# A change to a kernel

A Trainium2 kernel in raw Bass. Each change is traced through the code before it is run; then its result is given, and at the end why.

## The inputs

The reference program's inputs, by name, type and shape:

~~~text
x: float32 [32, 256, 512]
ctx_512: float32 [32, 256, 256]
L0_xattn_Wq: float32 [512, 512]
L0_xattn_bq: float32 [512]
L0_xattn_Wk: float32 [256, 512]
L0_xattn_bk: float32 [512]
L0_xattn_Wv: float32 [256, 512]
L0_xattn_bv: float32 [512]
L0_xattn_gamma: float32 [512]
L0_xattn_beta: float32 [512]
L1_xattn_Wq: float32 [512, 512]
L1_xattn_bq: float32 [512]
L1_xattn_Wk: float32 [256, 512]
L1_xattn_bk: float32 [512]
L1_xattn_Wv: float32 [256, 512]
L1_xattn_bv: float32 [512]
L1_xattn_Wo: float32 [512, 512]
L1_xattn_bo: float32 [512]
~~~

## The kernel

This version passes the check below. Parts that the changes do not touch are left out, as marked.

~~~python
from contextlib import ExitStack
import concourse.bass as bass
from concourse import mybir
F32 = mybir.dt.float32
F32R = mybir.dt.float32r
ALU = mybir.AluOpType
ACT = mybir.ActivationFunctionType
AX_X = mybir.AxisListType.X
P = 128
BANKS = 8
LOWEST = -3.4028235e38
EPS = 1e-6
FRONT = {"xT", "cT", "rb", "y", "s0", "rs", "wc", "pr"}
def tiles(name, n):
    return [(name, k) for k in range(n)]
STEADY = (tiles("xT", 4) + tiles("cT", 2) + tiles("y", 2) + tiles("nT", 4) + tiles("rb", 1) + tiles("s0", 2)
# ... lines 17 to 21 left out
PREP1C = [("u1", 0), ("wvo", 0), ("bo1", 0), ("wvo", 1)]
PREP_BANKS = (7, 0, 1, 2, 3, 4, 5, 6, 7) + (0, 1, 2, 3, 4, 5) + (6, 7, 2, 3, 6) + (3, 6, 4, 7)
def place_banks():
    bank, turn = {}, 0
# ... lines 26 to 33 left out
BANK = place_banks()
def front_only(order):
    return [t for t in order if t[0] in FRONT]
def insert_after(order, tile, extra):
    at = order.index(tile) + 1
    return order[:at] + extra + order[at:]
FIRST = insert_after(insert_after(insert_after(front_only(STEADY), ("y", 1), PREP1A), ("s0", 1), PREP1B),
# ... lines 41 to 43 left out
BANK["late", 2], BANK["late", 3] = 0, 1
# ... lines 45 to 47 left out
class Iteration:
    def __init__(self, pairs, known, j=None):
        self.pairs, self.known, self.j = pairs, known, j
        self.front = j is not None or known < pairs
        self.back = j is not None or known > 0
        self.parity = known % 2
        self.before_last, self.last = j is None and known == pairs - 1, j is None and known == pairs
    def times(self, per, plus):
        return self.known * per + plus if self.j is None else self.j * (2 * per) + (self.known * per + plus)
    def loads(self):
        n = 16 * (self.known // 2 + 1)
        return n if self.j is None else self.j * 16 + n
    def next_loads(self):
        n = 16 * ((self.known + 1) // 2 + 1)
        return n if self.j is None else self.j * 16 + n
    @property
    def more(self):
        return self.j is not None or self.known < self.pairs - 1
    def fill(self, tile):
        b = BANK[tile]
        def upto(order, end):
            return sum(1 for t in order[:end] if BANK[t] == b)
        if self.j is None and self.known == 0:
            return upto(FIRST, FIRST.index(tile) + 1)
        first, steady = upto(FIRST, len(FIRST)), upto(STEADY, len(STEADY))
        if self.last:
            before = first + (self.known - 2) * steady + upto(BEFORE_LAST, len(BEFORE_LAST))
            return before + upto(LAST, LAST.index(tile) + 1)
        return self.times(steady, first - steady + upto(STEADY, STEADY.index(tile) + 1))
def two_cross_attentions(nc, x, ctx, wq0, bq0, wk0, bk0, wv0, bv0, gamma, beta,
                         wq1, bq1, wk1, bk1, wv1, bv1, wo1, bo1, out):
    S, T, D = x.shape
    M, C = ctx.shape[1:]
    PAIRS = S // 2
    KD, KC = D // P, C // P
    J = 2 * T // P
    RT, RM = T // P, M // P
    SCALE = float(D) ** -0.5
    assert (T, M, D, C) == (256, 256, 512, 256) and wq0.shape == (D, D)
# ... lines 87 to 89 left out
    with ExitStack() as whole:
        def sb(name, shape, dt=F32, scope=whole):
            return scope.enter_context(nc.sbuf_tensor(name, shape, dt))
        def pair(name, shape, scope=whole):
            return sb(name + "_hi", shape, F32R, scope), sb(name + "_lo", shape, F32R, scope)
        def sem(name):
            return whole.enter_context(nc.semaphore(name))
# ... lines 97 to 116 left out
        E0 = sb("e0", [P, 2, RM, T])
# ... lines 118 to 126 left out
        neg0, sum0, rinv0 = (sb(n, [P, J]) for n in ("neg0", "sum0", "rinv0"))
# ... lines 128 to 130 left out
        var_eps = sb("var_eps", [P, J])
        rstd = sb("rstd", [P, J])
        waited = sb("waited", [P, 2])
        minus_half = sb("minus_half", [P, J])
# ... lines 135 to 142 left out
        W = pair("w", [P, 2, RM, T])
        WC = pair("wc", [P, 2, KC, T])
        CT, CN = [CT_even, CT_odd], [CN_even, CN_odd]
        with ExitStack() as stage1:
            wq1_sb = sb("wq1_sb", [P, KD, D], scope=stage1)
            wqT1 = sb("wqT1", [P, KD, D], scope=stage1)
            wk1_sb = sb("wk1_sb", [P, KC, D], scope=stage1)
            wkT1 = sb("wkT1", [P, KD, C], scope=stage1)
            wv1_sb = sb("wv1_sb", [P, KC, D], scope=stage1)
            wvT1 = sb("wvT1", [P, KD, C], scope=stage1)
            wo1_sb = sb("wo1_sb", [P, KD, D], scope=stage1)
            bo1_b = sb("bo1_b", [P, D], scope=stage1)
            bq0_b = sb("bq0_b", [P, D], scope=stage1)
            bk0_b = sb("bk0_b", [P, D], scope=stage1)
            bq1_b = sb("bq1_b", [P, D], scope=stage1)
            bk1_b = sb("bk1_b", [P, D], scope=stage1)
            betaq = sb("betaq", [P, KD], scope=stage1)
            dots = [sb(f"dots{n}", [P, KD + KC + 1], scope=stage1) for n in range(2)]
        NT = pair("nT", [P, KD, J * P])
        Y1 = pair("y1", [P, KC, J * P])
        PT = pair("pt", [P, 2, RM, T])
        PC = pair("pc", [P, 2, KC, T])
        E1 = sb("e1", [P, 2, RT, M])
        R = sb("r", [P, J, D])
        filled = [sem(f"filled{b}") for b in range(BANKS)]
        emptied = [sem(f"emptied{b}") for b in range(BANKS)]
        x_loaded = [sem("x_even_loaded"), sem("x_odd_loaded")]
        ctx_loaded = sem("ctx_loaded")
        last_stored = sem("last_stored")
        ROWS = 4
        rows_in_or_stored = sem("rows_in_or_stored")
        wq0_loaded = [sem(f"wq0_block{k}_loaded") for k in range(KD)]
        loaded = {n: sem(f"{n}_loaded") for n in
                  ("wk0", "wv0", "rows0", "rows1", "cols", "wq1", "wk1", "wv1", "wo1")}
        ident_ready, consts_ready, zeroed = sem("ident_ready"), sem("consts_ready"), sem("zeroed")
        wv0_hi, wv0_ready, gscale_ready = sem("wv0_rounded"), sem("wv0_ready"), sem("gscale_ready")
        dots_ready, u_ready, c_ready = sem("dots_ready"), sem("u_ready"), sem("c_ready")
# ... lines 180 to 186 stand in the diff
        bias_ready, x_biased = sem("bias_ready"), sem("x_biased")
        stats_ready, mv_ready = sem("stats_ready"), sem("mv_ready")
        var_ready, rstd_ready, n_ready = sem("var_ready"), sem("rstd_ready"), sem("n_ready")
        prod_ready, r1_ready = sem("prod_ready"), sem("r1_ready")
        negmx1_ready, neg1_ready, rinv1_ready = sem("negmx1_ready"), sem("neg1_ready"), sem("rinv1_ready")
        scaled_ready, resid_ready = sem("scaled_ready"), sem("resid_ready")
        block = whole.enter_context(nc.Block())
        def at(tile):
            return psum[BANK[tile]]
        def wait_filled(eng, it, name, k=0):
            eng.wait_ge(filled[BANK[name, k]], it.fill((name, k)))
# ... lines 198 to 203 stand in the diff
            iteration(Iteration(PAIRS, 0))
            with eng.Fori(0, (PAIRS - 2) // 2) as j:
                iteration(Iteration(PAIRS, 1, j))
                iteration(Iteration(PAIRS, 2, j))
            iteration(Iteration(PAIRS, PAIRS - 1))
            iteration(Iteration(PAIRS, PAIRS))
        @block.sync
        def _(sp):
            def known_early(it, value):
                if it.j is not None:
                    sp.compute_val(value)
                return value
            def rows_of(t, start):
                return t[bass.ds(start, J * P), :].rearrange("(j p) d -> p j d", p=P)
            def by_partition(v):
                return v.rearrange("(k p) -> p k", p=P)
            for k in range(KD):
                sp.dma_start(wq0_sb[:, k, :], wq0[k * P:(k + 1) * P, :]).then_inc(wq0_loaded[k], 16)
            sp.dma_start(wk0_sb[:], wk0.rearrange("(k p) e -> p k e", p=P)).then_inc(loaded["wk0"], 16)
            for t, v in ((bq0_b, bq0), (bk0_b, bk0)):
                sp.dma_start(t[:], v.partition_broadcast(P)).then_inc(loaded["rows0"], 16)
            sp.dma_start(XN[0][:], rows_of(x_rows, 0)).then_inc(x_loaded[0], 16)
            sp.dma_start(ctxn[:], rows_of(ctx_rows, 0)).then_inc(ctx_loaded, 16)
            sp.dma_start(wv0_sb[:], wv0.rearrange("(k p) e -> p k e", p=P)).then_inc(loaded["wv0"], 16)
            for t, v in ((bv0_b, bv0), (gamma_b, gamma), (beta_b, beta), (bo1_b, bo1)):
                sp.dma_start(t[:], v.partition_broadcast(P)).then_inc(rows_in_or_stored, 16)
            sp.dma_start(wq1_sb[:], wq1.rearrange("(k p) e -> p k e", p=P)).then_inc(loaded["wq1"], 16)
            for t, v in ((bq1_b, bq1), (bk1_b, bk1)):
                sp.dma_start(t[:], v.partition_broadcast(P)).then_inc(loaded["rows1"], 16)
            with nc.allow_non_contiguous_dma("two vectors, one element per partition"):
                for t, v in ((gamma_col, gamma), (bv1_col, bv1)):
                    sp.dma_start(t[:], by_partition(v)).then_inc(loaded["cols"], 16)
            sp.dma_start(wk1_sb[:], wk1.rearrange("(k p) e -> p k e", p=P)).then_inc(loaded["wk1"], 16)
            sp.dma_start(wv1_sb[:], wv1.rearrange("(k p) e -> p k e", p=P)).then_inc(loaded["wv1"], 16)
            sp.dma_start(wo1_sb[:], wo1.rearrange("(k p) e -> p k e", p=P)).then_inc(loaded["wo1"], 16)
            def iteration(it):
                if it.more:
# ... lines 241 to 243 left out
                if it.back and not it.last:
# ... lines 245 to 247 left out
                if it.more:
                    if it.back:
                        sp.wait_ge(n_ready, n_made)
                    sp.dma_start(XN[1 - it.parity][:], rows_of(x_rows, upcoming))\
                        .then_inc(x_loaded[1 - it.parity], 16)
                    sp.wait_ge(filled[BANK["cT", KC - 1]], cT_filled)
                    sp.wait_ge(cn_lo, cn_cut)
                    sp.dma_start(ctxn[:], rows_of(ctx_rows, upcoming)).then_inc(ctx_loaded, 16)
                if it.back and not it.before_last and not it.last:
                    for j in range(J):
                        sp.wait_ge(emptied[BANK["out", j]], out_made[j])
                    sp.dma_start(rows_of(out_rows, finished), R[:]).then_inc(rows_in_or_stored, 16)
                if it.last:
                    for j in range(J):
                        wait_emptied(sp, *((it, "late", j) if j in LATE else (before_last, "out", j)))
# ... lines 263 to 271 left out
        def _(pe):
            def begin(it, name, k=0):
                n = it.fill((name, k))
                if it.j is not None or n > 1:
                    pe.wait_ge(emptied[BANK[name, k]], n - 1)
                return at((name, k))
            def end(mm, name, k=0):
                mm.then_inc(filled[BANK[name, k]], 1)
# ... lines 280 to 285 left out
            def transposes(it, name, k, blocks):
                dst = begin(it, name, k)
                for n, src in enumerate(blocks):
# ... lines 289 to 313 left out
            def prepare0(it):
                pe.wait_ge(ident_ready, 2)
                for k in range(KD):
                    pe.wait_ge(wq0_loaded[k], 16)
                    for e in range(KD):
                        mm = pe.transpose(at(("wqT0", e))[:, k * P:(k + 1) * P], wq0_sb[:, k, e * P:(e + 1) * P],
# ... lines 320 to 336 left out
            def prepare1c(it):
                pe.wait_ge(u_ready, 2)
                spread(it, "u1", terms[1])
# ... lines 340 to 358 left out
            def transpose_n(it):
                pe.wait_ge(n_ready, it.times(J, 0))
# ... lines 361 to 375 left out
            def scores0(it):
# ... lines 377 to 379 left out
                for c in range(KC):
                    wait_emptied(pe, it, "cT", c)
                for b in range(2):
                    dst = begin(it, "s0", b)
                    for mt in range(RM):
                        m0 = b * M + mt * P
                        part = dst[:, mt * T:(mt + 1) * T]
                        terms = []
                        for c in range(KC):
                            terms += passes([h[:, c, m0:m0 + P] for h in ct],
                                            [h[:, c, b * T:(b + 1) * T] for h in Y])
                        mm = product(part, terms)
                    end(mm, "s0", b)
            def scores1(it):
                ct = CT[1 - it.parity]
                for c in range(KC):
                    wait_emptied(pe, it, "y1", c)
                for b in range(2):
                    dst = begin(it, "s1", b)
                    for tt in range(RT):
                        t0 = b * T + tt * P
                        terms = []
                        for c in range(KC):
                            terms += passes([h[:, c, t0:t0 + P] for h in Y1],
                                            [h[:, c, b * M:(b + 1) * M] for h in ct])
                        mm = product(dst[:, tt * M:(tt + 1) * M], terms)
                    end(mm, "s1", b)
            def weigh(it, name, b, cn, probs):
                dst = begin(it, name, b)
                for ct in range(KC):
                    terms = []
                    for mt in range(RM):
                        terms += passes([h[:, b * RM + mt, ct * P:(ct + 1) * P] for h in cn],
                                        [h[:, b, mt, :] for h in probs])
# ... lines 414 to 420 stand in the diff
            def row_sums(it):
                pe.wait_ge(w_lo_added, it.times(1, 1))
                dst = begin(it, "rs")
                end(product(dst[:], [(ones_r[:], W[0][:, :, mt, :]) for mt in range(RM)] + [(ones_r[:], w_lo_sum)]),
                    "rs")
            def transpose_probs(it, b):
                wait_emptied(pe, it, "s1", b)
                transposes(it, "pt", b, [E1[:, b, tt, mt * P:(mt + 1) * P] for mt in range(RM) for tt in range(RT)])
            def apply(it, name, j, source, left, right):
                b, tt = divmod(j, RT)
                if tt == 0:
                    wait_emptied(pe, before_last if name == "late" else it, source, b)
                dst = begin(it, name, j)
                terms = []
                for ct in range(KC):
                    terms += passes([h[:, b, ct, tt * P:(tt + 1) * P] for h in left], [h[:, ct, :] for h in right])
                end(product(dst[:], terms), name, j)
            def iteration(it):
                begin_it = it.j is None and it.known == 0
                if begin_it:
                    prepare0(it)
                if it.front:
                    transpose_inputs(it)
                    project(it, "y", "xT", WQK[0], XT)
                if begin_it:
                    prepare1a(it)
                if it.back:
                    transpose_n(it)
                if it.front:
                    spread_r0(it)
                    scores0(it)
                if begin_it:
                    prepare1b(it)
                if it.back:
# ... lines 455 to 457 left out
                if it.front:
# ... lines 459 to 461 left out
                if it.back:
# ... lines 463 to 465 left out
                if it.front:
# ... lines 467 to 470 left out
                if it.back:
                    transpose_probs(it, 0)
                    transpose_probs(it, 1)
                for b in range(2):
                    if it.front:
                        apply(it, "pr", 2 + b, "wc", WC, WV0)
                    if it.back:
# ... lines 478 to 481 left out
                if it.back:
                    for j in range(LATE[0] if it.before_last else J):
# ... lines 484 to 488 left out
        def _(act):
            def round_bank(it, name, k, dst, bias=None):
                wait_filled(act, it, name, k)
                if bias is not None:
                    i = act.activation(dst, at((name, k))[:], ACT.Identity, bias=bias)
                else:
                    i = act.activation(dst, at((name, k))[:], ACT.Copy)
                i.then_inc(hi[name] if name in hi else prep_hi, 1)
            def copy_bank(it, name, k, dst):
                wait_filled(act, it, name, k)
                act.activation(dst, at((name, k))[:], ACT.Copy).then_inc(emptied[BANK[name, k]], 1)
            def two(t, g):
                return t[:, 2 * g:2 * g + 2, :].rearrange("p k c -> p (k c)")
            def round_weights(it, L, k, scale):
                g, h = divmod(k, 2)
                wait_filled(act, it, f"wqk{L}", g)
                act.activation(WQK[L][0][:, k, :], at((f"wqk{L}", g))[:, h * C:(h + 1) * C], ACT.Copy,
                               scale=scale).then_inc(prep_hi, 1)
            def prepare0(it):
                for e in (0, 2):
                    copy_bank(it, "wqT0", e, wqT0[:, e, :])
                copy_bank(it, "wkT0", 0, two(wkT0, 0))
                for k in range(KD):
                    round_weights(it, 0, k, SCALE)
                copy_bank(it, "u0", 0, u_b[0][:])
                act.wait_ge(c_ready, 1)
            def prepare1a(it):
                for e in range(KD):
                    copy_bank(it, "wqT1", e, wqT1[:, e, :])
                for g in range(2):
                    copy_bank(it, "wkT1", g, two(wkT1, g))
            def prepare1b(it):
                for g in range(2):
                    copy_bank(it, "wvT1", g, two(wvT1, g))
                act.wait_ge(gscale_ready, 1)
                for k in range(KD):
                    round_weights(it, 1, k, gscale[:, k:k + 1])
            def cut_v0(it):
                act.wait_ge(loaded["wv0"], 16)
                act.activation(WV0[0][:], wv0_sb[:], ACT.Copy).then_inc(wv0_hi, 1)
            def prepare1c(it):
                copy_bank(it, "u1", 0, u_b[1][:])
                act.wait_ge(c_ready, 2)
                for c in range(KC):
# ... lines 533 to 551 stand in the diff
                    for tt in range(RT):
                        q = b * RT + tt
                        act.wait_ge(neg1_ready, it.times(J, q + 1 - J))
                        e = act.activation(E1[:, b, tt, :], at(("s1", b))[:, tt * M:(tt + 1) * M], ACT.Exp,
                                           bias=neg1[:, q:q + 1], accum_out=sum1[:, q:q + 1])
                    e.then_inc(emptied[BANK["s1", b]], 1)
# ... lines 558 to 566 stand in the diff
                act.wait_ge(r1_ready, it.times(J, 0))
                act.activation(r1s[:], r1[:], ACT.Identity, bias=ccol[1][:, KC:KC + 1]).then_inc(r1s_ready, 1)
            def next_row_terms0(it):
                for j in range(J):
                    act.wait_ge(xprod_ready, it.times(J, j + 1))
                    act.activation(xprod[:, j, :], xprod[:, j, :], ACT.Copy,
                                   accum_out=r0[:, j:j + 1]).then_inc(r0_ready, 1)
                act.wait_ge(r0_ready, it.times(J, 2 * J))
                act.activation(r0s[:], r0[:], ACT.Identity, bias=ccol[0][:, KC:KC + 1]).then_inc(r0s_ready, 1)
            def halves(t, b):
                return t[:, b].rearrange("p k t -> p (k t)")
            def iteration(it):
                begin_it = it.j is None and it.known == 0
                if begin_it:
                    prepare0(it)
                if it.front:
                    for k in range(KD):
                        round_bank(it, "xT", k, XT[0][:, k, :])
                    for c in range(KC):
                        round_bank(it, "cT", c, CT[it.parity][0][:, c, :])
                    act.wait_ge(ctx_loaded, it.times(16, 16))
                    act.activation(CN[it.parity][0][:], ctxn[:], ACT.Copy).then_inc(hi["cn"], 1)
# ... lines 589 to 595 stand in the diff
                if begin_it:
                    prepare1a(it)
                if it.back:
                    for k in range(KD):
# ... lines 600 to 608 stand in the diff
                    prepare1b(it)
                if it.back:
                    for c in range(KC):
                        round_bank(it, "y1", c, Y1[0][:, c, :], bias=ccol[1][:, c:c + 1])
                if it.front:
                    if begin_it:
                        act.wait_ge(rows_in_or_stored, 16 * ROWS)
                    for b in range(2):
                        round_bank(it, "wc", b, halves(WC[0], b))
                        bias_of_rows(it, b)
                    for j in range(2, J):
                        bias_of_rows(it, j)
# ... lines 621 to 634 stand in the diff
            counted = {"prep": 0, "dots": 0}
            def low(it, name, k, dst, high, bias=None, per=0, back=0):
                dve.wait_ge(hi[name], it.times(per, k + 1 - back * per))
                src = at((name, k))[:]
                if bias is not None:
                    i = dve.scalar_tensor_tensor(dst, src, bias, high.bitcast(F32), ALU.add, ALU.subtract)
                else:
                    i = dve.tensor_tensor(dst, src, high.bitcast(F32), ALU.subtract)
                i.then_inc(emptied[BANK[name, k]], 1)
            def low_weights(it, name, k, parts, bank_parts, scales):
                counted["prep"] += len(parts)
                dve.wait_ge(prep_hi, counted["prep"])
                for (high, lo), src, scale in zip(parts, bank_parts, scales):
                    i = dve.scalar_tensor_tensor(lo, src, scale, high.bitcast(F32), ALU.mult, ALU.subtract)
                i.then_inc(emptied[BANK[name, k]], 1)
            def low_wqk(it, L, scale_of):
                for g in range(KD // 2):
                    bank = at((f"wqk{L}", g))
                    low_weights(it, f"wqk{L}", g, [[h[:, 2 * g + n, :] for h in WQK[L]] for n in range(2)],
                                [bank[:, n * C:(n + 1) * C] for n in range(2)],
                                [scale_of(2 * g + n) for n in range(2)])
            def dot(dst, a, b):
                n = counted["dots"]
                counted["dots"] += 1
                if n >= J:
                    dve.wait_ge(dots_ready, n - J + 1)
                i = dve.tensor_tensor_reduce(N[:, n % J, :], a, b, 1.0, 0.0, ALU.mult, ALU.add, dst)
                i.then_inc(dots_ready, 1)
            def dots_done():
                dve.wait_ge(dots_ready, counted["dots"])
            def wq_bk(L, wq, bk):
                for k in range(KD):
                    dot(dots[L][:, k:k + 1], wq[:, k, :], bk[:])
            def wk_bq(L, wk, bq, bk):
                for c in range(KC):
# ... lines 670 to 672 left out
                dve.tensor_scalar(ccol[L], dots[L][:, KD:], SCALE, None, ALU.mult).then_inc(c_ready, 1)
            def prepare0(it):
                for e in (1, 3):
                    wait_filled(dve, it, "wqT0", e)
                    dve.tensor_copy(wqT0[:, e, :], at(("wqT0", e))[:]).then_inc(emptied[BANK["wqT0", e]], 1)
                wait_filled(dve, it, "wkT0", 1)
                dve.tensor_copy(wkT0[:, 2:4, :].rearrange("p k c -> p (k c)"), at(("wkT0", 1))[:])\
                   .then_inc(emptied[BANK["wkT0", 1]], 1)
# ... lines 681 to 687 left out
                dve.tensor_scalar(terms[0][:, :KD], dots[0][:, :KD], SCALE, None, ALU.mult).then_inc(u_ready, 1)
                low_wqk(it, 0, lambda k: SCALE)
            def prepare1a(it):
                dve.wait_ge(loaded["cols"], 16 * 2)
                dve.tensor_scalar(gscale[:], gamma_col[:], SCALE, None, ALU.mult).then_inc(gscale_ready, 1)
                dve.wait_ge(rows_in_or_stored, 16 * ROWS)
                dve.tensor_tensor(bo1_b[:], bo1_b[:], beta_b[:], ALU.add).then_inc(beta_added, 1)
            def cut_v0(it):
                dve.wait_ge(wv0_hi, 1)
                dve.tensor_tensor(WV0[1][:], wv0_sb[:], WV0[0][:].bitcast(F32), ALU.subtract).then_inc(wv0_ready, 1)
            def row_terms1(it):
# ... lines 699 to 703 left out
                dve.tensor_tensor(terms[1][:, :KD], dots[1][:, :KD], gscale[:], ALU.mult).then_inc(u_ready, 1)
                wait_filled(dve, it, "q1")
                dve.tensor_tensor(bq1_b[:], at(("q1", 0))[:], bq1_b[:], ALU.add).then_inc(emptied[BANK["q1", 0]], 1)
# ... lines 707 to 710 left out
                    dot(betaq[:, e:e + 1], wqT1[:, e, :], beta_b[:])
                dots_done()
            def prepare1b(it):
                low_wqk(it, 1, lambda k: gscale[:, k:k + 1])
            def column_terms1(it):
                wait_emptied(dve, it, "q1")
                dve.wait_ge(loaded["wk1"], 16)
                wk_bq(1, wk1_sb, bq1_b, bk1_b)
            def finish_beta(it):
                dve.wait_ge(beta_added, 1)
                wait_filled(dve, it, "bo1")
                dve.tensor_tensor(beta_b[:], at(("bo1", 0))[:], bo1_b[:], ALU.add)\
                   .then_inc(emptied[BANK["bo1", 0]], 1)
            def prepare1c(it):
                for c in range(KC):
                    low_weights(it, "wvo", c, [[h[:, c, :] for h in WVO]], [at(("wvo", c))[:]], [1.0])
            def first_row_terms0():
                dve.wait_ge(x_loaded[0], 16)
                wait_emptied(dve, Iteration(PAIRS, 0), "u0")
                for j in range(J):
                    if j:
                        dve.wait_ge(r0_ready, j)
                    dve.tensor_tensor_reduce(RB[:], XN[0][:, j, :], u_b[0][:], 1.0, 0.0, ALU.mult,
                                             ALU.add, r0[:, j:j + 1]).then_inc(r0_ready, 1)
                dve.wait_ge(r0_ready, J)
                dve.tensor_scalar(r0s[:], r0[:], ccol[0][:, KC:KC + 1], None, ALU.add).then_inc(r0s_ready, 1)
            def maxima0(it):
                for b in range(2):
                    if b == 0:
                        wait_emptied(dve, it, "rb")
                    wait_filled(dve, it, "s0", b)
                    dve.memset(waited[:, b:b + 1], 0.0)
                    for mt in range(RM):
                        q = b * RM + mt
# ... lines 745 to 751 stand in the diff
                    wait_filled(dve, it, "s1", b)
                    q = slice(b * RT, (b + 1) * RT)
                    dve.tensor_reduce(negmx1[:, q], at(("s1", b))[:].rearrange("p (t m) -> p t m", t=RT), AX_X,
                                      ALU.max, negate=True).then_inc(negmx1_ready, 1)
                    dve.wait_ge(negmx1_ready, it.times(2, b - 1))
                    for q in range(b * RT, (b + 1) * RT):
                        dve.tensor_scalar(neg1[:, q:q + 1], negmx1[:, q:q + 1], r1s[:, q:q + 1], r1s[:, q:q + 1],
                                          ALU.subtract, ALU.add).then_inc(neg1_ready, 1)
            def normalise0(it):
                for b in range(2):
                    dve.wait_ge(exp0_ready, it.times(2, b + 1))
                    q = slice(b * RM, (b + 1) * RM)
                    dve.reciprocal(rinv0[:, q], sum0[:, q]).then_inc(rinv0_ready, 1)
# ... lines 765 to 774 stand in the diff
                r = residual_of(pair_of or it)
                dve.scalar_tensor_tensor(r[:, j, :], at((name, j))[:], rinv1[:, j:j + 1], r[:, j, :],
                                         ALU.mult, ALU.add).then_inc(emptied[BANK[name, j]], 1)
            def norm_and_output(it):
                xn = XN[it.parity]
                def add(j):
                    wait_filled(dve, it, "pr", j)
                    dve.wait_ge(x_biased, it.times(J, j + 1))
                    dve.tensor_tensor(xn[:, j, :], at(("pr", j))[:], xn[:, j, :], ALU.add)\
                       .then_inc(emptied[BANK["pr", j]], 1)
                def statistics(j):
                    wait_emptied(dve, it, "pr", j)
                    dve.bn_stats(stats[:, j, :], xn[:, j, :]).then_inc(stats_ready, 1)
                def aggregate(b):
                    for j in range(b * RT, (b + 1) * RT):
                        dve.bn_aggr(mv[:, j, :], stats[:, j, :]).then_inc(mv_ready, 1)
                    dve.wait_ge(mv_ready, it.times(J, (b + 1) * RT))
                    q = slice(b * RT, (b + 1) * RT)
                    dve.tensor_scalar(var_eps[:, q], mv[:, q, 1], EPS, None, ALU.add).then_inc(var_ready, 1)
                def normalise(j):
                    dve.wait_ge(rstd_ready, it.times(2, j // RT + 1))
                    dve.tensor_scalar(N[:, j, :], xn[:, j, :], mv[:, j, 0:1], rstd[:, j:j + 1], ALU.subtract,
                                      ALU.mult).then_inc(n_ready, 1)
                def cut_pc(b):
                    low(it, "pc", b, halves(PC[1], b), halves(PC[0], b), per=2, back=1)
                def cut_pt(b):
                    low(it, "pt", b, halves(PT[1], b), halves(PT[0], b), per=2, back=1)
                if it.front:
                    add(0)
                    statistics(0)
                    add(1)
                if it.back:
                    cut_pt(0)
                    cut_pt(1)
                if it.front:
                    statistics(1)
                if it.back:
# ... lines 812 to 815 left out
                if it.front:
                    dve.wait_ge(stats_ready, it.times(J, RT))
# ... lines 818 to 820 left out
                if it.back:
                    cut_pc(0)
                if it.front:
                    if it.back:
# ... lines 825 to 830 left out
                if it.before_last:
                    dve.wait_ge(stats_ready, it.times(J, J))
                    aggregate(1)
                if it.back:
                    cut_pc(1)
                if it.before_last:
                    normalise(2)
                    normalise(3)
                if it.back:
                    dve.wait_ge(rinv1_ready, it.times(1, 0))
                    output(it, 0)
                    if it.front and not it.before_last:
                        dve.wait_ge(stats_ready, it.times(J, J))
                    output(it, 1)
                if it.front and not it.before_last:
                    if not it.back:
                        dve.wait_ge(stats_ready, it.times(J, J))
                    aggregate(1)
                    if not it.back:
                        finish_beta(it)
                if it.back and not it.before_last:
                    output(it, 2)
                if it.front and not it.before_last:
                    normalise(2)
                    normalise(3)
                if it.back and not it.before_last:
# ... lines 857 to 859 left out
            def iteration(it):
                begin_it = it.j is None and it.known == 0
                if begin_it:
                    prepare0(it)
                if it.front:
# ... lines 865 to 875 left out
                if it.back:
                    for k in range(KD):
                        low(it, "nT", k, NT[1][:, k, :], NT[0][:, k, :], per=KD, back=1)
                if it.front:
# ... lines 880 to 882 left out
                if it.front:
# ... lines 884 to 886 left out
                if it.back:
                    for c in range(KC):
                        low(it, "y1", c, Y1[1][:, c, :], Y1[0][:, c, :], bias=ccol[1][:, c:c + 1], per=KC, back=1)
                if it.front:
                    wait_filled(dve, it, "rs")
                    for j in range(J):
                        q = slice(j * P, (j + 1) * P)
                        i = dve.tensor_tensor_reduce(halves(E0, 0)[:, q], at(("rs", 0))[:, q], ident[:], 1.0, 0.0,
                                                     ALU.mult, ALU.add, rs[:, j:j + 1])
                    i.then_inc(emptied[BANK["rs", 0]], 1)
                    for b in range(2):
                        low(it, "wc", b, halves(WC[1], b), halves(WC[0], b), per=2)
                if begin_it:
                    prepare1b(it)
                    column_terms1(it)
                if it.last:
                    output(it, 2, "late", before_last)
                if it.back:
                    maxima1(it)
                if it.last:
                    output(it, 3, "late", before_last)
                norm_and_output(it)
                if begin_it:
                    prepare1c(it)
            run(dve, iteration)
        @block.gpsimd
        def _(pool):
            pool.memset(ones_r[:].bitcast(F32), 1.0).then_inc(consts_ready, 1)
            pool.memset(ident[:], 0.0).then_inc(ident_ready, 1)
            pool.wait_ge(ident_ready, 1)
            pool.affine_select(out=ident[:], in_=ident[:], compare_op=ALU.not_equal, fill=1.0, base=0,
                               pattern=[[-1, P]], channel_multiplier=1).then_inc(ident_ready, 1)
            pool.memset(minus_half[:], -0.5).then_inc(consts_ready, 1)
            pool.wait_ge(consts_ready, 2)
            def cut_ctx(it):
                pool.wait_ge(hi["cn"], it.times(1, 1))
                pool.tensor_tensor(CN[it.parity][1][:], ctxn[:], CN[it.parity][0][:].bitcast(F32), ALU.subtract)\
                    .then_inc(cn_lo, 1)
            def bv_wo():
                pool.wait_ge(loaded["wo1"], 16)
                pool.wait_ge(loaded["cols"], 16 * 2)
                pool.wait_ge(u_ready, 2)
                pool.tensor_tensor(wq1_sb[:], wo1_sb[:], bv1_col[:].unsqueeze(2).to_broadcast([P, KD, D]), ALU.mult)\
                    .then_inc(bvwo_ready, 1)
                for half in (2, 1):
# ... lines 932 to 947 stand in the diff
                    wait_emptied(pool, it, "u0")
                wait_filled(pool, it, "y", KC - 1)
                pool.wait_ge(x_loaded[1 - it.parity], it.next_loads())
                for j in range(J):
# ... lines 952 to 958 stand in the diff
                xn = XN[it.parity]
                for j in range(J):
                    pool.wait_ge(bias_ready, it.times(J, j + 1))
                    pool.tensor_tensor(xn[:, j, :], bias[j], xn[:, j, :], ALU.add).then_inc(x_biased, 1)
            def scale_n(it):
                if not it.last:
                    pool.wait_ge(rows_in_or_stored, it.times(16, 16 * (ROWS - 1)))
                r = residual_of(it)
                for j in range(J):
                    pool.wait_ge(n_ready, it.times(J, j + 1 - J))
                    pool.tensor_tensor(r[:, j, :], N[:, j, :], gamma_b[:], ALU.mult).then_inc(scaled_ready, 1)
            def add_beta(it, blocks):
                r = residual_of(it)
                for j in blocks:
                    pool.wait_ge(scaled_ready, it.times(J, j + 1 - J))
# ... lines 974 to 1003 stand in the diff
            run(pool, guarded)
_INS = ['x', 'ctx_512', 'L0_xattn_Wq', 'L0_xattn_bq', 'L0_xattn_Wk', 'L0_xattn_bk', 'L0_xattn_Wv', 'L0_xattn_bv',
        'L0_xattn_gamma', 'L0_xattn_beta', 'L1_xattn_Wq', 'L1_xattn_bq', 'L1_xattn_Wk', 'L1_xattn_bk',
        'L1_xattn_Wv', 'L1_xattn_bv', 'L1_xattn_Wo', 'L1_xattn_bo']
def kernel(**inputs):
    import numpy as _np
    import concourse.bacc as _bacc
    from concourse import mybir as _mybir
    from concourse.bass_utils import run_bass_kernel_spmd as _run
    nc = _bacc.Bacc("TRN2", target_bir_lowering=False, num_devices=1)
    arrays, args = {}, []
    for name in _INS:
        a = _np.ascontiguousarray(inputs[name])
        arrays[f"in_{name}_dram"] = a
        args.append(nc.dram_tensor(f"in_{name}_dram", a.shape, _mybir.dt.from_np(a.dtype), kind="ExternalInput").ap())
    args.append(nc.dram_tensor("out_0_dram", inputs['x'].shape, _mybir.dt.float32, kind="ExternalOutput").ap())
    two_cross_attentions(nc, *args)
    r = _run(nc, [arrays], core_ids=[0])
    return r.results[0]["out_0_dram"]
~~~

## The check

Each version is built for the chip and then run in the instruction-level simulator with its race detector on. The run must end, and the outputs must be finite and agree with the reference within bounds. A version can fail by a data race, a semaphore race, a deadlock, NaN or inf, wrong values, a read of memory that it has not written, or a refusal by the build. The simulator fills memory that was never written with NaN and refuses most reads of bytes that still belong to an earlier tile.

## Change 1, to the kernel above

~~~diff
--- before.py
+++ after.py
@@ -180,7 +180,7 @@
         bvwo_ready, beta_added = sem("bvwo_ready"), sem("beta_added_to_bo")
         prep_hi = sem("prep_hi")
         hi = {n: sem(f"{n}_hi_ready") for n in ("xT", "cT", "cn", "y", "w", "wc", "nT", "y1", "pt", "pc")}
-        cn_lo, w_lo, w_lo_added = sem("cn_lo_ready"), sem("w_lo_ready"), sem("w_lo_added")
+        cn_lo, w_lo_added = sem("cn_lo_ready"), sem("w_lo_added")
         r0_ready, r0s_ready, exp0_ready = sem("r0_ready"), sem("r0s_ready"), sem("exp0_ready")
         xprod_ready, r1s_ready = sem("xprod_ready"), sem("r1s_ready")
         neg0_ready, rinv0_ready = sem("neg0_ready"), sem("rinv0_ready")
@@ -198,6 +198,8 @@
         def wait_emptied(eng, it, name, k=0):
             eng.wait_ge(emptied[BANK[name, k]], it.fill((name, k)))
         before_last = Iteration(PAIRS, PAIRS - 1)
+        def probs0(b, mt):
+            return at(("s0", b))[:, mt * T:(mt + 1) * T]
         def residual_of(it):
             return XN[1 - before_last.parity] if it.last else R
         def run(eng, iteration):
@@ -414,7 +416,7 @@
                     mm = product(dst[:, ct * T:(ct + 1) * T], terms)
                 end(mm, name, b)
             def weigh0(it, b):
-                pe.wait_ge(w_lo, it.times(2 * RM, (b + 1) * RM))
+                wait_emptied(pe, it, "s0", b)
                 if b == 0:
                     pe.wait_ge(cn_lo, it.times(1, 1))
                 weigh(it, "wc", b, CN[it.parity], W)
@@ -533,19 +535,18 @@
                     round_bank(it, "wvo", c, WVO[0][:, c, :])
             def softmax0(it):
                 for b in range(2):
-                    act.wait_ge(neg0_ready, it.times(2, b + 1))
                     for mt in range(RM):
                         q = b * RM + mt
-                        if mt == RM - 1:
-                            wait_emptied(act, it, "s0", b)
-                        e = act.activation(E0[:, b, mt, :], E0[:, b, mt, :], ACT.Exp, scale=-1.0,
+                        if mt == 0:
+                            act.wait_ge(neg0_ready, it.times(2, b + 1))
+                        e = act.activation(probs0(b, mt), E0[:, b, mt, :], ACT.Exp, scale=-1.0,
                                            bias=neg0[:, q:q + 1], accum_out=sum0[:, q:q + 1])
                     e.then_inc(exp0_ready, 1)
                 for b in range(2):
                     act.wait_ge(rinv0_ready, it.times(2, b + 1))
                     for mt in range(RM):
                         q = b * RM + mt
-                        act.activation(W[0][:, b, mt, :], E0[:, b, mt, :], ACT.Copy,
+                        act.activation(W[0][:, b, mt, :], probs0(b, mt), ACT.Copy,
                                        scale=rinv0[:, q:q + 1]).then_inc(hi["w"], 1)
             def softmax1(it):
                 for b in range(2):
@@ -558,9 +559,9 @@
             def bias_of_rows(it, j):
                 wait_emptied(act, it, "rs")
                 act.activation(bias[j], bv0_b[:], ACT.Copy, scale=rs[:, j:j + 1]).then_inc(bias_ready, 1)
-            def row_terms(it, blocks):
+            def row_terms(it, blocks, back):
                 for j in blocks:
-                    act.wait_ge(prod_ready, it.times(J, j + 1 - J))
+                    act.wait_ge(prod_ready, it.times(J, j + 1 - back * J))
                     act.activation(prod[j % 2][:], prod[j % 2][:], ACT.Copy,
                                    accum_out=r1[:, j:j + 1]).then_inc(r1_ready, 1)
             def shifted_row_terms(it):
@@ -589,7 +590,8 @@
                     if begin_it:
                         cut_v0(it)
                 if it.back:
-                    row_terms(it, (0, 1))
+                    row_terms(it, (2, 3), 1)
+                    shifted_row_terms(it)
                 if it.front:
                     for c in range(KC):
                         round_bank(it, "y", c, Y[0][:, c, :], bias=ccol[0][:, c:c + 1])
@@ -600,9 +602,6 @@
                         round_bank(it, "nT", k, NT[0][:, k, :])
                 if it.front:
                     copy_bank(it, "rb", 0, RB[:])
-                if it.back:
-                    row_terms(it, (2, 3))
-                    shifted_row_terms(it)
                 if it.front:
                     softmax0(it)
                 if begin_it:
@@ -621,14 +620,17 @@
                 if it.back:
                     softmax1(it)
                 if begin_it:
+                    next_row_terms0(it)
                     prepare1c(it)
                 if it.back:
                     for b in range(2):
                         round_bank(it, "pt", b, halves(PT[0], b))
                     for b in range(2):
                         round_bank(it, "pc", b, halves(PC[0], b))
-                if it.more:
+                if it.more and it.back:
                     next_row_terms0(it)
+                if it.front:
+                    row_terms(it, (0, 1), 0)
             run(act, iteration)
         @block.vector
         def _(dve):
@@ -745,7 +747,7 @@
                         i = dve.tensor_tensor_reduce(E0[:, b, mt, :], at(("s0", b))[:, mt * T:(mt + 1) * T],
                                                      RB[:, b * T:(b + 1) * T], -1.0, -LOWEST, ALU.add, ALU.min,
                                                      neg0[:, q:q + 1])
-                        i.then_inc(*((emptied[BANK["s0", b]], 1) if mt == RM - 1 else (neg0_ready, 1)))
+                    i.then_inc(neg0_ready, 1)
             def maxima1(it):
                 dve.wait_ge(r1s_ready, it.times(1, 0))
                 for b in range(2):
@@ -765,10 +767,11 @@
                 for b in range(2):
                     for mt in range(RM):
                         q = b * RM + mt
-                        dve.wait_ge(hi["w"], it.times(2 * RM, q + 1))
-                        dve.scalar_tensor_tensor(W[1][:, b, mt, :], E0[:, b, mt, :], rinv0[:, q:q + 1],
-                                                 W[0][:, b, mt, :].bitcast(F32), ALU.mult, ALU.subtract)\
-                           .then_inc(w_lo, 1)
+                        if mt == 0:
+                            dve.wait_ge(hi["w"], it.times(2 * RM, (b + 1) * RM))
+                        i = dve.scalar_tensor_tensor(W[1][:, b, mt, :], probs0(b, mt), rinv0[:, q:q + 1],
+                                                     W[0][:, b, mt, :].bitcast(F32), ALU.mult, ALU.subtract)
+                    i.then_inc(emptied[BANK["s0", b]], 1)
             def output(it, j, name="out", pair_of=None):
                 wait_filled(dve, it, name, j)
                 dve.wait_ge(resid_ready, (pair_of or it).times(J, j + 1 - J))
@@ -932,16 +935,15 @@
                     pool.wait_ge(bvwo_ready, 3 - half)
                     pool.tensor_tensor(wq1_sb[:, 0:half, :], wq1_sb[:, 0:half, :], wq1_sb[:, half:2 * half, :],
                                        ALU.add).then_inc(bvwo_ready, 1)
-            def rstds(it):
-                for b in range(2):
-                    pool.wait_ge(var_ready, it.times(2, b + 1))
-                    q = slice(b * RT, (b + 1) * RT)
-                    pool.tensor_tensor(rstd[:, q], var_eps[:, q], minus_half[:, q], ALU.pow).then_inc(rstd_ready, 1)
-            def row_products(it, blocks):
+            def rstd_of(it, b):
+                pool.wait_ge(var_ready, it.times(2, b + 1))
+                q = slice(b * RT, (b + 1) * RT)
+                pool.tensor_tensor(rstd[:, q], var_eps[:, q], minus_half[:, q], ALU.pow).then_inc(rstd_ready, 1)
+            def row_products(it, blocks, back):
                 for j in blocks:
-                    pool.wait_ge(n_ready, it.times(J, j + 1 - J))
+                    pool.wait_ge(n_ready, it.times(J, max(j, blocks[-1]) + 1 - back * J))
                     if j >= 2:
-                        pool.wait_ge(r1_ready, it.times(J, j - 1 - J))
+                        pool.wait_ge(r1_ready, it.times(J, j - 1 - back * J))
                     pool.tensor_tensor(prod[j % 2][:], N[:, j, :], u_b[1][:], ALU.mult).then_inc(prod_ready, 1)
             def next_column_products(it):
                 if it.j is None and it.known == 0:
@@ -952,7 +954,7 @@
                     pool.tensor_tensor(xprod[:, j, :], XN[1 - it.parity][:, j, :], u_b[0][:], ALU.mult)\
                         .then_inc(xprod_ready, 1)
             def add_w_lo(it):
-                pool.wait_ge(w_lo, it.times(2 * RM, 2 * RM))
+                wait_emptied(pool, it, "s0", 1)
                 pool.tensor_tensor(w_lo_sum.rearrange("p (b t) -> p b t", b=2), W[1][:, :, 0, :].bitcast(F32),
                                    W[1][:, :, 1, :].bitcast(F32), ALU.add).then_inc(w_lo_added, 1)
             def add_bias(it):
@@ -974,30 +976,32 @@
                     pool.tensor_tensor(r[:, j, :], r[:, j, :], beta_b[:], ALU.add).then_inc(resid_ready, 1)
             def iteration(it):
                 if it.back:
-                    row_products(it, (0, 1))
+                    row_products(it, (2, 3), 1)
                 if it.front:
                     cut_ctx(it)
                 if it.back:
-                    row_products(it, (2, 3))
                     scale_n(it)
                 if it.more:
                     next_column_products(it)
                 if it.front:
                     add_w_lo(it)
                 if it.back:
-                    add_beta(it, (0, 1))
+                    add_beta(it, range(J))
                 if it.j is None and it.known == 0:
                     bv_wo()
                 if it.front:
                     add_bias(it)
-                if it.back:
-                    add_beta(it, (2, 3))
-                if it.front:
-                    rstds(it)
+                    rstd_of(it, 0)
+                    if it.before_last:
+                        rstd_of(it, 1)
+                    if it.j is None and it.known == 0:
+                        wait_emptied(pool, it, "u1")
+                    row_products(it, (0, 1), 0)
+                    if not it.before_last:
+                        rstd_of(it, 1)
             def guarded(it):
                 if it.j is None and it.known == 0:
                     iteration(it)
-                    wait_emptied(pool, it, "u1")
                     wait_emptied(pool, it, "bo1")
                 else:
                     iteration(it)
~~~

### Trace

1. Hunks in order.
 - The semaphore `w_lo` is deleted.
 - `probs0(b, mt)` names a 256-column half of the bank of tile `("s0", b)`.
 - `weigh0` on PE waits for `emptied` of s0 instead of `w_lo`.
 - `softmax0` writes the exponentials into the s0 bank and makes W[0] from there. It drops its s0 wait and keeps one `neg0_ready` wait per b.
 - ACT `row_terms` takes `back`. Blocks (2, 3) and `shifted_row_terms` move before the y rounding, blocks (0, 1) go to the end of the front iteration, and the first `next_row_terms0` moves before `prepare1c`.
 - `maxima0` increments `neg0_ready` once per b and no longer empties s0.
 - `normalise0` reads `probs0`, waits on `hi["w"]` once per b and empties s0.
 - Pool: `rstds` is split, `row_products` takes `back`, `add_w_lo` waits on s0, `add_beta` is merged, and the u1 wait moves inside the first iteration.

2. Is `neg0_ready` counted right? Before, only mt=0 incremented it, which is 2 per pair. Now `i.then_inc(neg0_ready, 1)` stands after the mt loop, also 2. ACT waits `it.times(2, b + 1)`: 1 and 2 at known=0, 3 and 4 at known=1. The increment sits on the mt=1 reduction, and the VectorE queue is FIFO, so both halves of bank b have been read and both `neg0` columns written before ACT overwrites the bank.

3. Can two engines meet in an s0 bank? The Trainium skill's PSUM page says two engines in one bank and quadrant collide even on disjoint columns. For bank b the order is:
 - PE fills it.
 - DVE reads it, then `neg0_ready`.
 - ACT writes both halves, then `exp0_ready`.
 - DVE takes reciprocals from SBUF, then `rinv0_ready`.
 - ACT reads both halves, then `hi["w"]`.
 - DVE waits `it.times(2 * RM, (b + 1) * RM)`, which is 2 and 4 at known=0, reads both halves, and increments `emptied`.

 Waiting for the whole of b rather than q+1 keeps DVE off the bank while ACT reads its second half. ACT on bank 1 beside DVE on bank 0 uses two tiles in use at once, hence two banks. ACT's own read after write passes through `exp0_ready` and `rinv0_ready`. No overlap remains.

4. Are the operands legal? ACT writes 4-byte elements to PSUM from SBUF, with an SBUF accumulator. `scalar_tensor_tensor` has one PSUM tensor (`probs0`), one SBUF tensor and an SBUF scalar. Pool still touches SBUF only. ACT's writes do not alter `has_written`, and s0 receives no further matmul before it is emptied. All are allowed.

5. Who relied on `w_lo`? `weigh0` for b waits for s0 b emptied. That increment follows both W[1] writes and the `hi["w"]` wait, so W[0] and W[1] are both covered. `add_w_lo` waits only for s0 1. DVE runs b=0 before b=1 in a FIFO queue, so all four parts are written. No printed line still names `w_lo`.

6. Does holding s0 longer create a cycle? In a steady iteration normalise0 needs only ACT's softmax0, and softmax0 needs only DVE's maxima and reciprocals. ACT does y1 after softmax0, so a tile waiting behind s0 waits for work that does not need it. In the first iteration the five banks `(6, 7, 2, 3, 6)` of PREP1B come after s0. ACT's `prepare1b` is after softmax0, and DVE's is after the wc cut. `row_terms1`, however, waits for `q1` on DVE, and its call, `place_banks` and PREP1B's order are left out. If that call stood between maxima0 and normalise0, with q1 behind a tile in an s0 bank, a cycle would exist. The printed lines do not show it, so this stays a residual risk.

7. Do the product counts agree?
 - At known=0 Pool runs (0, 1) with `back` 0, so `prod_ready` reaches 2.
 - At known=1 it runs (2, 3), reaching 4, then (0, 1), reaching 6.
 - ACT waits 1 and 2 at known=0, then `4 + j + 1 - 4` = 3 and 4, then 5 and 6.
 - At the last iteration, known=PAIRS, (2, 3) ends at 4·PAIRS.

 `shifted_row_terms` waits `r1_ready` of known·4: 4 at known=1, made of 2 from iteration 0 and 2 just done. In the loop, 4 more per pair follows `times`.

8. May Pool overwrite `prod`? For j=2, known=1 it waits r1_ready ≥ 1, for j=3 ≥ 2, so blocks 0 and 1 have been consumed. For j=0, 1 there is no direct wait against ACT's reads of blocks 2 and 3. ACT, though, waits for all r1 in `shifted_row_terms`, then rounds y. That leads through s0, W, wc and pr to `var_ready`, which `rstd_of(it, 0)` waits for before `row_products(it, (0, 1), 0)`. Ordered.

9. Is r1 overwritten too soon? Blocks 0 and 1 write r1 at the end of the iteration, after the same engine's shifted read. `r1s_ready` to maxima1 to `neg1_ready` to softmax1 orders it besides. Old r1s readers are ordered by the previous softmax1 in the same way.

10. Does N stay intact? `row_products` (0, 1) waits `n_ready` ≥ known·4 + `max(j, 1) + 1` = known·4+2, and (2, 3) waits for known·4. The next `normalise(0)` waits for `rstd_ready`. That comes after scale_n, whose completion `add_beta` waits on through `scaled_ready`, and after the r1 chain of step 8. PE's reads finish before nT is cut, ahead of s0's softmax on DVE. No write overtakes a read.

11. Does the split of rstd deadlock? Outside the before-last pair, rstd 1 follows products that need n_ready known·4+2, hence normalise(0) and (1), which need `rstd_ready` known·2+1 only. In the before-last pair both `rstd_of` come first, matching DVE's `aggregate(1)` before output. `aggregate(1)` needs statistics, not products. ACT's wait at its end delays nothing that normalise needs.

12. First iteration: Pool now waits for u1 between rstd 0 and rstd 1. ACT copies u1 after `next_row_terms0`, whose xprod Pool made earlier. PE fills u1 before bo1 in PREP1C, and DVE's `finish_beta` already needs bo1 before `normalise(2)`. So u1 does not depend on rstd 1. `u_b[1]` is written before the first product. `wait_emptied(pool, it, "bo1")` still precedes the first add_beta, at known=1.

13. `next_row_terms0` in iteration 0 waits r0_ready 8: 4 from DVE and 4 its own. r0s readers on PE finish before rb is copied by ACT, earlier in ACT's queue. Later iterations call it under `it.more and it.back`, so once each.

14. Merged `add_beta` follows scale_n and waits for each `scaled_ready`. It sits before add_bias and needs nothing of the current front. The resid counts stay 4 per pair.

15. Weighing: counts, banks and buffer reuse all close. The riskiest new access is ACT's exponential written over s0 while DVE could still read it. It is closed by `act.wait_ge(neg0_ready, it.times(2, b + 1))` with the increment after both halves. The one open point is a first-iteration cycle through the unseen PREP1B placement. The forecast is a pass.

Verdict before the run: it passes the check (chance of passing: 77 in 100).

### Result

The version passed the check. It also gave the right result on a Trainium2 chip.

## Why change 1 passed

A near version failed with a data race:

~~~text
PsumBankConflict: PSUM bank conflict (core 0): Activation WRITE(bank4) and the earlier DVE READ(bank4) both use PSUM bank 4, partitions 0-31, and nothing orders them: the earlier instruction is DVE instruction #47 and engine Activation is only synchronized with DVE instructions through #46.
[cut]
~~~

From that version to this one:

~~~diff
--- before.py
+++ after.py
@@ -538,5 +538,6 @@
                     for mt in range(RM):
                         q = b * RM + mt
-                        act.wait_ge(neg0_ready, it.times(2 * RM, q + 1))
+                        if mt == 0:
+                            act.wait_ge(neg0_ready, it.times(2, b + 1))
                         e = act.activation(probs0(b, mt), E0[:, b, mt, :], ACT.Exp, scale=-1.0,
                                            bias=neg0[:, q:q + 1], accum_out=sum0[:, q:q + 1])
@@ -620,4 +621,5 @@
                     softmax1(it)
                 if begin_it:
+                    next_row_terms0(it)
                     prepare1c(it)
                 if it.back:
@@ -626,5 +628,5 @@
                     for b in range(2):
                         round_bank(it, "pc", b, halves(PC[0], b))
-                if it.more:
+                if it.more and it.back:
                     next_row_terms0(it)
                 if it.front:
@@ -746,5 +748,5 @@
                                                      RB[:, b * T:(b + 1) * T], -1.0, -LOWEST, ALU.add, ALU.min,
                                                      neg0[:, q:q + 1])
-                        i.then_inc(neg0_ready, 1)
+                    i.then_inc(neg0_ready, 1)
             def maxima1(it):
                 dve.wait_ge(r1s_ready, it.times(1, 0))
@@ -766,5 +768,6 @@
                     for mt in range(RM):
                         q = b * RM + mt
-                        dve.wait_ge(hi["w"], it.times(2 * RM, q + 1))
+                        if mt == 0:
+                            dve.wait_ge(hi["w"], it.times(2 * RM, (b + 1) * RM))
                         i = dve.scalar_tensor_tensor(W[1][:, b, mt, :], probs0(b, mt), rinv0[:, q:q + 1],
                                                      W[0][:, b, mt, :].bitcast(F32), ALU.mult, ALU.subtract)
@@ -992,4 +995,6 @@
                     if it.before_last:
                         rstd_of(it, 1)
+                    if it.j is None and it.known == 0:
+                        wait_emptied(pool, it, "u1")
                     row_products(it, (0, 1), 0)
                     if not it.before_last:
@@ -998,5 +1003,4 @@
                 if it.j is None and it.known == 0:
                     iteration(it)
-                    wait_emptied(pool, it, "u1")
                     wait_emptied(pool, it, "bo1")
                 else:
~~~

The place most likely to break was the s0 bank, where ACT now writes the exponentials into `probs0(b, mt)`, a half of the bank that DVE's `maxima0` reads in two reductions. The rule is the skill's PSUM page: two engines may not access one bank and quadrant at once, disjoint columns and read against read included.

What keeps it: `i.then_inc(neg0_ready, 1)` stands after the mt loop, so it rides on the second reduction, and ACT waits `it.times(2, b + 1)` before its first write. Both reads of the bank are then over.

The near version incremented per reduction and waited `it.times(2 * RM, q + 1)`. ACT could start on half 0 after the first reduction while DVE read half 1. The message fits: ACT's write in bank4 against DVE's read #47, ACT synchronized only through #46. Likely #46 and #47 are the two reductions of one b; the message names no lines.

The `hi["w"]` wait closes the like pair later: DVE reads for W[1] only after both of ACT's reads of that bank. The near version waited `q + 1`, which allows ACT's second read beside DVE's first. That overlap was not reached by the printed message.

The trace in hindsight. Step 3 decided it, with step 2's placement of the increment.

The last sentence of step 13 is too broad; the rest of the step stands: "Later iterations call it under `it.more and it.back`, so once each" fails for the before-last pair, where `self.known < self.pairs - 1` makes `it.more` false, and for the last; neither calls it.

Step 6 left the first-iteration cycle open because `place_banks`, PREP1B and the call of `row_terms1` are left out; the pass settles that it does not occur. Steps 10 and 13 also rest on left-out lines, for PE's reads and the first row terms.

To carry over. When a change lets a second engine write a PSUM bank in parts, check that its wait covers every earlier access of the whole bank by the other engine, not only of the part it writes.
